# A change to a kernel

A Trainium2 kernel in Tile for eight cores. Each change is traced through the code before it is run; then its result is given, and at the end why.

## The inputs

From the reference program:

~~~python
kernel_name = 'mk_flamingo_gated_d1_seqx_r4_3d3011'
~~~

The reference program's inputs, by name, type and shape, before any split over the cores:

~~~text
x: bfloat16 [4, 512, 512]
ctx_1024: bfloat16 [4, 512, 256]
g_xattn: bfloat16 [1]
g_ffn: bfloat16 [1]
L0_xattn_in_proj_w: bfloat16 [512, 256]
L0_xattn_conv_w: bfloat16 [512, 4]
L0_xattn_conv_b: bfloat16 [512]
L0_xattn_x_proj_w: bfloat16 [48, 512]
L0_xattn_dt_proj_w: bfloat16 [512, 16]
L0_xattn_dt_proj_b: bfloat16 [512]
L0_xattn_A_log: bfloat16 [512, 16]
L0_xattn_D: bfloat16 [512]
L0_ffn_Wr: bfloat16 [32, 512]
L0_ffn_U: bfloat16 [32, 512, 16]
L0_ffn_V: bfloat16 [32, 16, 512]
L0_ffn_attr: bfloat16 [32, 32]
L0_ffn_Wa: bfloat16 [1, 32]
~~~

## The kernel

This version passes the check below.

~~~python
import functools
from types import SimpleNamespace
from concourse import bass, mybir
from concourse.libnrt import (
    TRN2_NUM_CORES_PER_NODE,
    PhysicalAddress,
    get_dma_mask_from_physical,
    logical_to_physical_core_id,
)
from concourse.masks import make_identity
from concourse.kernels.custom_comms.operand import DstId, remote_transfer
F32 = mybir.dt.float32
BF = mybir.dt.bfloat16
ALU = mybir.AluOpType
AF = mybir.ActivationFunctionType
NODE = TRN2_NUM_CORES_PER_NODE
L = 512
NCH = 3
OFF = (0, 256, 384)
WID = (256, 128, 128)
TBS = (128, 64, 64)
N = 16
NH = 4
def input_shard_spec():
    b = ("core_a", "core_b")
    return {
        "x": (b, None, None),
        "ctx_1024": (b, None, None),
        "L0_xattn_dt_proj_w": ("hbm", None),
        "L0_xattn_dt_proj_b": ("hbm",),
        "L0_xattn_A_log": ("hbm", None),
        "L0_xattn_D": ("hbm",),
    }
def _engines(mask, k):
    out, m = 0, 0
    for e in range(16):
        if mask >> e & 1 and m < k:
            out |= 1 << e
            m += 1
    assert m == k, (mask, k)
    return out
@functools.cache
def _plan(node_id_4):
    phys_of = [logical_to_physical_core_id(lg, node_id_4, trn_type="TRN2") for lg in range(NODE)]
    progs = {}
    for lg, ps in enumerate(phys_of):
        base = lg - lg % 8
        rank = lg % 8
        me, mate, root = ps, phys_of[base + (rank ^ 1)], phys_of[base]
        m_mate = get_dma_mask_from_physical(ps, mate)
        e_mate = _engines(m_mate, 8)
        e_self = _engines(get_dma_mask_from_physical(ps, ps) & ~e_mate, 8)
        e_root = _engines(get_dma_mask_from_physical(ps, root), 8)
        progs[ps] = (rank, (me, e_self), (mate, e_mate), (root, e_root))
    return tuple(progs[ph] for ph in range(NODE))
def kernel(tc, ins, outs):
    engines = {mybir.EngineType.PE, mybir.EngineType.Activation, mybir.EngineType.DVE,
               mybir.EngineType.Pool, mybir.EngineType.SP}
    with (
        tc.sbuf_pool(name="const", bufs=1) as cp,
        tc.sbuf_pool(name="work", bufs=6) as wp,
        tc.sbuf_pool(name="small", bufs=2) as sp,
        tc.psum_pool(name="psA", bufs=2) as psA,
        tc.psum_pool(name="psB", bufs=3) as psB,
        tc.psum_pool(name="psY", bufs=1) as psY,
        tc.manual_schedule(engines=engines),
    ):
        _emit(tc, ins, outs[0], cp, wp, sp, psA, psB, psY)
def _emit(tc, ins, out, cp, wp, sp, psA, psB, psY):
    nc = tc.nc
    V, S, G, T, SY = nc.vector, nc.scalar, nc.gpsimd, nc.tensor, nc.sync
    x, ctx = ins["x"], ins["ctx_1024"]
    P = "L0_xattn_"
    n_arms = NODE if _plan(0) == _plan(1) else 4 * NODE
    U32 = mybir.dt.uint32
    def cst(shape, dt, name):
        return cp.tile(shape, dt, name=name)
    def pa(shape, dt=F32):
        return psA.tile(shape, dt, name="pa")
    def pbt(shape, dt=F32):
        return psB.tile(shape, dt, name="pb")
    ctx_s = cst([128, 4, 256], BF, "ctx_s")
    w_s = cst([128, 4, 256], BF, "w_s")
    xp_s = cst([48, 512], BF, "xp_s")
    cw_s = cst([128, 4, 4], BF, "cw_s")
    cb_s = cst([128, 4], BF, "cb_s")
    dtw_s = cst([128, 2, 16], BF, "dtw_s")
    dtb_s = cst([128, 2], BF, "dtb_s")
    al_s = cst([128, 2, 16], BF, "al_s")
    D_s = cst([128, 2], BF, "D_s")
    gx_s = cst([128, 2], BF, "gx_s")
    xz_s = cst([128, 2, 512], BF, "xz_s")
    xr_s = cst([128, NCH, 512], BF, "xr_s")
    U_s = cst([128, 4, 512], BF, "U_s")
    V_s = cst([128, 4, 512], BF, "V_s")
    wr_s = cst([32, 512], BF, "wr_s")
    at_s = cst([32, 32], BF, "at_s")
    wa_s = cst([32, 1], BF, "wa_s")
    scr = nc.dram_tensor("c_rows", [N, L], BF)
    scrB = nc.dram_tensor("b_diag", [128, 4 * 64 * N], BF)
    S.dma_start(out=w_s[:], in_=ins[P + "in_proj_w"][:, :].rearrange("(t p) d -> p t d", p=128))
    SY.dma_start(out=ctx_s[:], in_=ctx[0].rearrange("(t p) d -> p t d", p=128))
    S.dma_start(out=cw_s[:], in_=ins[P + "conv_w"][:, :].rearrange("(t p) k -> p t k", p=128))
    SY.dma_start(out=xp_s[:], in_=ins[P + "x_proj_w"][:, :])
    SY.dma_start(out=dtw_s[:], in_=ins[P + "dt_proj_w"][:, :].rearrange("(t p) k -> p t k", p=128))
    SY.dma_start(out=cb_s[:], in_=ins[P + "conv_b"][:].rearrange("(t p) -> p t", p=128))
    SY.dma_start(out=dtb_s[:], in_=ins[P + "dt_proj_b"][:].rearrange("(t p) -> p t", p=128))
    SY.dma_start(out=al_s[:], in_=ins[P + "A_log"][:, :].rearrange("(t p) k -> p t k", p=128))
    SY.dma_start(out=D_s[:], in_=ins[P + "D"][:].rearrange("(t p) -> p t", p=128))
    warm = cst([128, 512], BF, "warm")
    V.memset(warm[:].bitcast(U32), 0)
    hs = SY.partition_id() % 2
    for t in range(2):
        SY.dma_start(out=xz_s[:, t, :], in_=x[0, bass.ds(hs * 256 + t * 128, 128), :])
    SY.dma_start(out=scrB[:, :].rearrange("p (a f) -> p a f", a=8), in_=warm[:].unsqueeze(1).broadcast_to([128, 8, 512]))
    SY.dma_start(out=wr_s[:], in_=ins["L0_ffn_Wr"][:, :])
    SY.dma_start(out=at_s[:], in_=ins["L0_ffn_attr"][:, :])
    SY.dma_start(out=wa_s[:], in_=ins["L0_ffn_Wa"][:, :].rearrange("o a -> a o"))
    for c in range(NCH):
        SY.dma_start(out=xr_s[:TBS[c], c, :], in_=x[0, bass.ds(hs * TBS[c] + OFF[c], TBS[c]), :])
    Uv = ins["L0_ffn_U"][:, :, :].rearrange("s (t p) r -> p t s r", p=128)
    def load_u(t):
        SY.dma_start(out=U_s[:, t, :].rearrange("p (s r) -> p s r", r=16), in_=Uv[:, t])
    for t in range(4):
        load_u(t)
    ident = cst([128, 128], BF, "ident")
    make_identity(nc, ident[:])
    G.dma_start(out=gx_s[:, 0:1], in_=ins["g_xattn"][:].unsqueeze(0).broadcast_to([128, 1]))
    G.dma_start(out=gx_s[:, 1:2], in_=ins["g_ffn"][:].unsqueeze(0).broadcast_to([128, 1]))
    S.preload_act_table_set("silu_and_others")
    pw = pbt([128, 512])
    for i in range(7):
        T.matmul(pw[:], warm[:, 0:128], warm[:], start=True, stop=True)
    idS = cst([128, 64], BF, "idS")
    G.tensor_tensor(idS[:], ident[:, 0:64], ident[:, 64:128], ALU.add)
    idN = cst([128, 64, NH], BF, "idN")
    G.tensor_copy(idN[:], idS[:].unsqueeze(2).broadcast_to([128, 64, NH]))
    mhalf = cst([128, 2], F32, "mhalf")
    V.memset(mhalf[:], -0.5)
    mone = cst([128, 1], F32, "mone")
    V.memset(mone[:], -1.0)
    eps = cst([128, 1], F32, "eps")
    V.memset(eps[:], 1e-5)
    ncmean = cst([128, 128], BF, "ncmean")
    V.memset(ncmean[:], -1.0 / 512)
    xin = cst([128, 4, 3 + L], BF, "xin")
    V.memset(xin[:, :, 0:3], 0.0)
    Wrc = cst([128, 4, 33], BF, "Wrc")
    V.memset(Wrc[:, :, 32:33], -1.0 / 512)
    big = cst([128, 2], F32, "big")
    V.memset(big[:], 1.0e30)
    hv = V.partition_id() % 2
    hg = G.partition_id() % 2
    Gt0 = cst([128, 8, 512], BF, "Gt0")
    Gt1 = cst([128, 4, 512], BF, "Gt1")
    Gt2 = cst([128, 4, 512], BF, "Gt2")
    Gt = [Gt0[:], Gt1[:], Gt2[:]]
    ctxT = cst([128, 2, 512], BF, "ctxT")
    wT = cst([128, 2, 512], BF, "wT")
    xpT = cst([128, 4, 48], BF, "xpT")
    dtT = cst([16, 2, 128], BF, "dtT")
    W2T = cst([128, 4, 256], BF, "W2T")
    cwf = cst([128, 4, 4], F32, "cwf")
    cbf = cst([128, 4], F32, "cbf")
    cdg = cst([128, 4, 4, 128], BF, "cdg")
    dtbf = cst([128, 2], F32, "dtbf")
    Df = cst([128, 2], F32, "Df")
    tg = cst([128, 2], F32, "tg")
    u = cst([128, 4, L], BF, "u")
    uo = cst([128, 2, L], BF, "uo")
    sz = cst([128, 2, L], BF, "sz")
    xd = cst([N, L], BF, "xd")
    BT = cst([128, 4, N], BF, "BT")
    dgB = cst([128, 4, 2, 64, 8], BF, "dgB")
    dgH = cst([128, 4, 64, NH], BF, "dgH")
    dgG = cst([128, 2, 64, NH], BF, "dgG")
    nA = cst([128, 2, N], F32, "nA")
    delta = cst([128, 2, L], F32, "delta")
    duP = cst([128, 2, 4, 256], BF, "duP")
    G.memset(duP[:].rearrange("p a b c -> p (a b c)").bitcast(U32), 0)
    duT = cst([128, 2, 2, 4, 128], BF, "duT")
    Cb = cst([128, N, L], BF, "Cb")
    mn = cst([128, 2, L], F32, "mn")
    Ddg = cst([128, 2, 128], BF, "Ddg")
    def tr_w(eh):
        q = pa([128, 2, 256], BF)
        for t in range(2):
            for d in range(2):
                T.transpose(q[:, d, t * 128:(t + 1) * 128], w_s[:, 2 * eh + t, d * 128:(d + 1) * 128], ident[:])
        V.tensor_copy(wT[:, :, eh * 256:(eh + 1) * 256], q[:])
    for d in range(2):
        q = pbt([128, 512], BF)
        for t in range(4):
            T.transpose(q[:, t * 128:(t + 1) * 128], ctx_s[:, t, d * 128:(d + 1) * 128], ident[:])
        S.copy(ctxT[:, d, :], q[:])
    tr_w(0)
    G.tensor_copy(cwf[:, 1:4], cw_s[:, 1:4])
    V.tensor_copy(cwf[:, 0:1], cw_s[:, 0:1])
    def mk_cdg(e):
        eng = V if e < 1 else G
        for k in range(4):
            eng.tensor_scalar(cdg[:, e, k, :], ident[:], cwf[:, e, k:k + 1], 1.0, ALU.mult, ALU.mult)
    def in_proj(e):
        q = pbt([128, 512])
        for d in range(2):
            T.matmul(q[:], wT[:, d, e * 128:(e + 1) * 128], ctxT[:, d, :], start=d == 0, stop=d == 1)
        if e == 0:
            S.copy(xin[:, e, 3:], q[:])
        else:
            V.tensor_copy(xin[:, e, 3:], q[:])
    def conv(e):
        q = pbt([128, 512])
        for k in range(4):
            T.matmul(q[:], cdg[:, e, k, :], xin[:, e, k:k + L], start=k == 0, stop=k == 3)
        S.activation(u[:, e, :], q[:], AF.Silu, bias=cbf[:, e:e + 1])
    mk_cdg(0)
    in_proj(0)
    tr_w(1)
    G.tensor_copy(cbf[:], cb_s[:])
    in_proj(1)
    mk_cdg(1)
    mk_cdg(2)
    mk_cdg(3)
    G.tensor_copy(dtbf[:], dtb_s[:])
    G.tensor_copy(Df[:], D_s[:])
    q = pa([128, 4, 48], BF)
    for e in range(4):
        T.transpose(q[:, e, :], xp_s[:, e * 128:(e + 1) * 128], ident[0:48, 0:48])
    S.copy(xpT[:], q[:])
    q = pa([16, 2, 128], BF)
    for e in range(2):
        T.transpose(q[:, e, :], dtw_s[:, e, :], ident[:])
    S.copy(dtT[:], q[:])
    st6 = cst([128, 2, 6], F32, "st6")
    mvz = cst([128, 2, 2], F32, "mvz")
    rz = cst([128, 2], F32, "rz")
    nmz = cst([128, 2], F32, "nmz")
    mrz = cst([128, 2], F32, "mrz")
    sg = cst([128, 2, L], BF, "sg")
    def z_stats(t):
        V.bn_stats(st6[:, t, :], xz_s[:, t, :])
        V.bn_aggr(mvz[:, t, :], st6[:, t, :])
    def z_rstd():
        V.tensor_scalar(rz[:], mvz[:, :, 1], 1e-5, None, ALU.add)
        G.tensor_tensor(rz[:], rz[:], mhalf[:], ALU.pow)
        G.tensor_tensor(mrz[:], mvz[:, :, 0], rz[:], ALU.mult)
        G.tensor_scalar(nmz[:], mrz[:], -1.0, 1.0, ALU.mult, ALU.mult)
    def z_silu(t):
        S.activation(sg[:, t, :], xz_s[:, t, :], AF.Silu, scale=rz[:, t:t + 1], bias=nmz[:, t:t + 1])
    def z_scale(t):
        G.tensor_scalar(sz[:, t, :], sg[:, t, :], tg[:, 0:1], 1.0, ALU.mult, ALU.mult)
    z_stats(0)
    z_stats(1)
    z_rstd()
    in_proj(2)
    conv(0)
    in_proj(3)
    for k in range(2):
        q = pa([128, 2, 256])
        for j in range(2):
            T.matmul(q[:, j, :], xp_s[0:16, (2 * k + j) * 128:(2 * k + j + 1) * 128],
                     dtT[:].rearrange("p a b -> p (a b)"), start=True, stop=True)
        V.tensor_copy(W2T[:, 2 * k:2 * k + 2], q[:])
    S.activation(tg[:], gx_s[:], AF.Tanh)
    z_silu(0)
    conv(1)
    for e in range(2):
        G.tensor_scalar(Ddg[:, e, :], ident[:], Df[:, e:e + 1], 1.0, ALU.mult, ALU.mult)
    conv(2)
    z_silu(1)
    conv(3)
    S.preload_act_table_set("natural_log_exp_and_others")
    pd = {}
    H = [slice(0, 256), slice(256, 512)]
    def dt_mm(e):
        pd[e] = pa([128, L])
        for k in range(3):
            T.matmul(pd[e][:], W2T[:, k, e * 128:(e + 1) * 128], u[:, k, :], start=k == 0, stop=False, skip_group_check=True)
    def dt_mm_last(e):
        for c in range(2):
            T.matmul(pd[e][:, H[c]], W2T[:, 3, e * 128:(e + 1) * 128], u[:, 3, H[c]], start=False, stop=True, skip_group_check=True)
    def sp_min(e, sl, eng=V):
        eng.tensor_scalar(mn[:, e, sl], pd[e][:, sl], dtbf[:, e:e + 1], 60.0, ALU.add, ALU.min)
    def sp_act(e, sl):
        S.activation(mn[:, e, sl], mn[:, e, sl], AF.Exp)
        S.activation(mn[:, e, sl], mn[:, e, sl], AF.Ln, bias=1.0)
    sixty = cst([128, 1], F32, "sixty")
    G.memset(sixty[:], 60.0)
    s_b = cst([128, 2], F32, "s_b")
    G.tensor_scalar(s_b[:], dtbf[:], -1.0, 60.0, ALU.mult, ALU.add)
    def sp_relu(e, sl):
        S.activation(mn[:, e, sl], pd[e][:, sl], AF.Relu, scale=-1.0, bias=s_b[:, e:e + 1])
    def sp_act2(e, sl):
        S.activation(mn[:, e, sl], mn[:, e, sl], AF.Exp, scale=-1.0, bias=sixty[:])
        S.activation(mn[:, e, sl], mn[:, e, sl], AF.Ln, bias=1.0)
    def sp_max(e, sl):
        V.scalar_tensor_tensor(delta[:, e, sl], pd[e][:, sl], dtbf[:, e:e + 1], mn[:, e, sl], ALU.add, ALU.max)
    def mk_du(e, c, eng, hr):
        blk = slice(0, 4) if c is None else slice(2 * c, 2 * c + 2)
        sl = slice(0, L) if c is None else H[c]
        eng.tensor_tensor(
            duP[:, e, blk].rearrange("p i (q k) -> p i q k", k=64)[:, :, 0:4:3, :],
            delta[:, e, sl].rearrange("p (i h k) -> p i h k", h=2, k=64),
            u[:, bass.ds(hr * 2 + e, 1), sl].rearrange("p o (i h k) -> p (o i) h k", h=2, k=64), ALU.mult)
    qT = {}
    def tr_duT(e, c, al=pbt):
        qT[(e, c)] = q = al([128, 2, 2, 128], BF)
        for i in range(2):
            for h in range(2):
                T.transpose(q[:, h, i, :], duP[:, e, 2 * c + i, h * 128:(h + 1) * 128], ident[:])
    def cp_duT(e, c, eng):
        eng(duT[:, e, :, 2 * c:2 * c + 2], qT.pop((e, c))[:])
    def mk_dgH(c):
        for lb in range(2 * c, 2 * c + 2):
            V.tensor_tensor(dgH[:, lb], idN[:], BT[:, lb, 0:NH].unsqueeze(1).broadcast_to([128, 64, NH]), ALU.mult)
    def mk_dgG():
        for lb in range(2):
            G.tensor_tensor(dgG[:, lb], idN[:], BT[:, lb, NH:2 * NH].unsqueeze(1).broadcast_to([128, 64, NH]), ALU.mult)
    def diag(lb, n0, n1):
        if n1 <= NH:
            return dgH[:, lb, :, n0:n1]
        if n1 <= 2 * NH and lb < 2:
            return dgG[:, lb, :, n0 - NH:n1 - NH]
        return dgB[:, lb, n0 // 8, :, n0 % 8:n0 % 8 + n1 - n0]
    dt_mm(0)
    dt_mm_last(0)
    q = pbt([128, 4, N])
    for lb in range(4):
        for e in range(4):
            T.matmul(q[:, lb, :], u[:, e, lb * 128:(lb + 1) * 128], xpT[:, e, 16:32], start=e == 0, stop=e == 3)
    px16 = pbt([N, L])
    for e in range(4):
        T.matmul(px16[:], xpT[:, e, 32:48], u[:, e, :], start=e == 0, stop=e == 3)
    dt_mm(1)
    dt_mm_last(1)
    sp_min(0, H[0])
    sp_act(0, H[0])
    sp_min(0, H[1])
    V.tensor_copy(BT[:], q[:])
    for hf in range(2):
        SY.dma_start(
            out=bass.AP(tensor=scrB, offset=hf * 64 * 4 * 64 * N, ap=[[4 * 64 * N + 8, 64], [512, 8], [1, 8]]),
            in_=BT[hf * 64:(hf + 1) * 64].rearrange("p b (h n) -> p (b h) n", h=2))
    mk_dgH(0)
    S.activation(nA[:], al_s[:], AF.Exp)
    G.tensor_scalar(nA[:], nA[:], -1.0, 1.0, ALU.mult, ALU.mult)
    S.copy(xd[:], px16[:])
    sp_act(0, H[1])
    SY.dma_start(out=scr[:, :], in_=xd[:])
    def ld_diag(lb0, lb1, h):
        SY.dma_start(
            out=dgB[:, lb0:lb1, h].rearrange("p b l n -> p b (l n)"),
            in_=scrB[:, :].rearrange("p (b h f) -> p b h f", b=4, h=2)[:, lb0:lb1, h])
    def ld_c(n0, n1, sl):
        SY.dma_start(out=Cb[:, n0:n1, sl], in_=scr[n0:n1, sl].unsqueeze(0).broadcast_to([128, n1 - n0, sl.stop - sl.start]))
    ld_c(0, 4, H[0])
    ld_diag(0, 2, 1)
    ld_diag(2, 3, 1)
    ld_c(4, 8, H[0])
    ld_c(8, 12, slice(0, 384))
    ld_c(12, N, slice(0, 384))
    ld_diag(3, 4, 1)
    ld_diag(2, 4, 0)
    ld_c(0, 8, H[1])
    ld_c(8, N, slice(384, L))
    sp_max(0, H[0])
    mk_du(0, 0, V, hv)
    mk_dgH(1)
    G.tensor_copy(uo[:], u[:, bass.ds(hg * 2, 2), :])
    mk_dgG()
    for t in range(2):
        z_scale(t)
    SY.dma_start(out=V_s[:], in_=ins["L0_ffn_V"][:, :, :].rearrange("s r h -> (s r) h").rearrange("(t p) h -> p t h", p=128))
    units = [(0, n, 2, 0, 256) for n in range(0, 8, 2)]
    units += [(0, n, 1, 0, 384) for n in range(8, N)]
    units += [(1, n, 2, 0, 256) for n in range(0, N, 2)]
    units += [(0, n, 4, 256, 384) for n in range(0, 8, 4)]
    units += [(1, n, 4, 256, 384) for n in range(0, N, 4)]
    units += [(e, n, 4, 384, 512) for e in range(2) for n in range(0, N, 4)]
    NU = len(units)
    pbs, dAs, hcs = {}, {}, {}
    a0 = cst([128, 2, 2, N], F32, "a0")
    a0h = cst([128, 2, 2, N], BF, "a0h")
    hA = [cst([128, 8 + 8 * e, 256], BF, f"hA{e}") for e in range(2)]
    hD = cst([128, 8, 384], BF, "hD")
    dC = cst([128, 8, 128], F32, "dC")
    fresh = set()
    hC = [[cdg[:].rearrange("p a b c -> p (a b) c"), xin[:].rearrange("p a b -> p (a b)")[:, 0:N * 128].rearrange("p (a b) -> p a b", a=N)],
          [cst([128, N, 128], BF, f"hC1{k}")[:] for k in range(2)]]
    dH = [cst([128, 2, 8, 128], F32, "dH0"), cst([128, 2, N, 128], F32, "dH1")]
    def hid(e, n0, n1, lo):
        if lo > 256 or (lo and (e or n0 < 8)):
            return hC[e][OFF.index(lo) - 1][:, n0:n1, :]
        if e == 0 and n0 >= 8:
            return hD[:, n0 - 8:n1 - 8, :]
        return hA[e][:, n0:n1, :]
    dn = cst([128, 2, 2, N], F32, "dn")
    def carry_dn(e):
        V.tensor_tensor(dn[:, e], nA[:, e, :].unsqueeze(1).broadcast_to([128, 2, N]),
                        delta[:, e, OFF[1]:L:128].unsqueeze(2).broadcast_to([128, 2, N]), ALU.mult)
    def carry_a(e):
        S.activation(a0[:, e], dn[:, e], AF.Exp)
    def carry(e, k, n0, n1):
        lo = 0 if k == 0 or (e == 0 and n0 >= 8) else OFF[1]
        V.tensor_tensor(a0h[:, e, k, n0:n1], a0[:, e, k, n0:n1], hid(e, n0, n1, lo)[:, :, OFF[k + 1] - 1 - lo], ALU.mult)
    def cut_at(e, *cols):
        st = cols[1] - cols[0] if len(cols) > 1 else 1
        S.copy(delta[:, e, cols[0]:cols[-1] + 1:st], big[:, 0:len(cols)])
        fresh.update((e, col) for col in cols)
    def b_mm(i):
        e, n, cnt, lo, hi = units[i]
        w = hi - lo
        pbs[i] = q = pbt([128, 512])
        qv = q[:, 0:cnt * w].rearrange("p (j l) -> p j l", j=cnt)
        for lb in range(lo // 128, hi // 128):
            for h in range(2):
                o = lb * 128 - lo + h * 64
                if cnt == 1:
                    T.matmul(q[:, o:o + 64], duT[:, e, h, lb, :], diag(lb, n, n + 1).rearrange("p l n -> p (l n)"), start=True, stop=True)
                else:
                    T.matmul(qv[:, :, o:o + 64], duT[:, e, h, lb, :], diag(lb, n, n + cnt).rearrange("p l n -> p n l"),
                             start=True, stop=lo == 0, skip_group_check=True)
        if lo:
            T.matmul(qv[:, :, 0], ident[:], a0h[:, e, OFF.index(lo) - 1, n:n + cnt], start=False, stop=True, skip_group_check=True)
    def exps(i):
        e, n, cnt, lo, hi = units[i]
        if lo:
            return
        if cnt == 1:
            dAs[i] = d = wp.tile([128, 512], F32, name="dA", bufs=5)
            S.activation(d[:, 0:hi], delta[:, e, 0:hi], AF.Exp, scale=nA[:, e, n:n + 1])
        else:
            dAs[i] = d = wp.tile([128, 512], F32, name="dA", bufs=5)
            assert e == 0 or (1, 0) in fresh
            for j in range(2):
                S.activation(d[:, H[j]], delta[:, e, H[0]], AF.Exp, scale=nA[:, e, n + j:n + j + 1])
    def exps_hi(e, n):
        assert (e, 384) in fresh and (e == 0 or (e, 256) in fresh)
        S.activation(dH[e][:, :, n, :], delta[:, e, H[1]].rearrange("p (c l) -> p c l", c=2), AF.Exp, scale=nA[:, e, n:n + 1])
    def exps_c2(n):
        assert (0, 384) in fresh
        S.activation(dC[:, n - 8, :], delta[:, 0, OFF[2]:L], AF.Exp, scale=nA[:, 0, n:n + 1])
    def zero0(n):
        V.memset(dH[0][:, 0, n:n + 4, 0], 0.0)
        if n:
            fresh.add((0, 256))
    def scan(i):
        e, n, cnt, lo, hi = units[i]
        q = pbs.pop(i)
        w = hi - lo
        h = hid(e, n, n + cnt, lo).rearrange("p j l -> p (j l)")
        if lo == 0:
            d = dAs.pop(i)[:, 0:cnt * w]
        elif e == 0 and n >= 8:
            d = dC[:, n - 8:n - 4, :].rearrange("p j l -> p (j l)")
        else:
            assert (e, lo) in fresh or i == 20
            d = dH[e][:, OFF.index(lo) - 1, n:n + 4, :].rearrange("p j l -> p (j l)")
        for sl in H if e == 0 and cnt == 2 else [slice(0, cnt * w)]:
            V.tensor_tensor_scan(h[:, sl], d[:, sl], q[:, sl], 0.0, ALU.mult, ALU.add)
    def hcm(i):
        e, n, cnt, lo, hi = units[i]
        w = hi - lo
        hcs[i] = t = wp.tile([128, 512], BF, name="hc", bufs=6)
        G = nc.vector if i in (19, 25, NU - 1) else nc.gpsimd
        G.tensor_tensor(t[:, 0:cnt * w].rearrange("p (j l) -> p j l", j=cnt), hid(e, n, n + cnt, lo), Cb[:, n:n + cnt, lo:hi], ALU.mult)
    pys = {}
    left = {}
    def parts(i):
        e, n, cnt, lo, hi = units[i]
        return [(e, k) for k in range(NCH) if lo <= OFF[k] < hi]
    for i in range(NU):
        for ek in parts(i):
            left[ek] = left.get(ek, 0) + units[i][2]
    done_py = []
    def y_begin(e, c):
        if e == 0:
            t = psY.tile([128, L], F32, name="py0")
            T.matmul(t[:], Ddg[:, e, :], uo[:, e, :], start=True, stop=False, skip_group_check=True)
            for k in range(NCH):
                pys[(0, k)] = t[:, OFF[k]:OFF[k] + WID[k]]
            pys["all"] = t
        else:
            w = WID[c]
            t = psY.tile([128, w], F32, name="py1")
            T.matmul(t[:], Ddg[:, e, :], uo[:, e, OFF[c]:OFF[c] + w], start=True, stop=False, skip_group_check=True)
            pys[(e, c)] = t[:]
    def y_mm(i):
        e, n, cnt, lo, hi = units[i]
        w = hi - lo
        t = hcs.pop(i)
        ek = parts(i)
        for k in ek:
            if k not in pys:
                y_begin(*k)
            left[k] -= cnt
            if left[k] == 0:
                done_py.append(k)
        dst = pys["all"][:, lo:hi] if len(ek) > 1 else pys[ek[0]]
        for j in range(cnt):
            T.matmul(dst, ident[:], t[:, j * w:(j + 1) * w], start=False, stop=left[ek[0]] == 0 and j == cnt - 1, skip_group_check=True)
    y2 = [cst([128, 2, 2, TBS[c]], BF, f"y2_{c}") for c in range(NCH)]
    yr = [cst([128, 4, TBS[c]], BF, f"yr_{c}") for c in range(NCH)]
    o_s = cst([128, NCH, 512], BF, "o_s")
    yc = mn[:, 0, :]
    def y_cp(c):
        assert left[(0, c)] == 0
        S.copy(yc[:, OFF[c]:OFF[c] + WID[c]], pys[(0, c)])
    def y_end0(c):
        sl = slice(OFF[c], OFF[c] + WID[c])
        G.tensor_tensor(
            y2[c][:, :, 0, :], yc[:, sl].rearrange("p (b l) -> p b l", b=2),
            sz[:, 0, sl].rearrange("p (b l) -> p b l", b=2), ALU.mult)
    def y_end(e, c):
        assert left[(e, c)] == 0
        sl = slice(OFF[c], OFF[c] + WID[c])
        V.tensor_tensor(
            y2[c][:, :, e, :], pys[(e, c)].rearrange("p (b l) -> p b l", b=2),
            sz[:, e, sl].rearrange("p (b l) -> p b l", b=2), ALU.mult)
    WrT = cst([128, 4, 32], BF, "WrT")
    UM = cst([128, 512], BF, "UM")
    Uc = cst([128, 4, 512], BF, "Uc")
    awb = cst([128, 32], F32, "awb")
    xrT = cst([128, NCH, 4, 128], BF, "xrT")
    def set_wr():
        q = pa([128, 4, 32], BF)
        for t in range(4):
            T.transpose(q[:, t, :], wr_s[:, t * 128:(t + 1) * 128], ident[0:32, 0:32])
        S.copy(WrT[:], q[:])
    def set_wrc():
        q = pa([128, 4, 32])
        for t in range(4):
            T.matmul(q[:, t, :], ident[:], WrT[:, t, :], start=True, stop=False)
            for k in range(4):
                T.matmul(q[:, t, :], ncmean[:], WrT[:, k, :], start=False, stop=k == 3)
        S.copy(Wrc[:, :, 0:32], q[:])
    um = {}
    def set_um(k):
        if k == 0:
            um["q"] = pa([128, 512])
        for t in range(2 * k, 2 * k + 2):
            T.matmul(um["q"][:], ncmean[:], U_s[:, t, :], start=t == 0, stop=t == 3)
        if k:
            S.copy(UM[:], um["q"][:])
    def set_uc(t):
        V.tensor_tensor(Uc[:, t, :], U_s[:, t, :], UM[:], ALU.add)
    atT = cst([32, 32], BF, "atT")
    def set_at():
        q = pa([32, 32], BF)
        T.transpose(q[:], at_s[:], ident[0:32, 0:32])
        S.copy(atT[:], q[:])
    def set_aw():
        q = pa([128, 32])
        T.matmul(q[:], wa_s[:].broadcast_to([32, 128]), atT[:], start=True, stop=True)
        S.activation(awb[:], q[:], AF.Exp, scale=-1.0)
        S.activation(awb[:], awb[:], AF.Ln, bias=1.0)
        S.activation(awb[:], awb[:], AF.Exp, scale=-1.0)
        G.tensor_scalar(awb[:], awb[:], 0.2, 1.0, ALU.mult, ALU.mult)
    def set_xrT(c):
        tp = TBS[c]
        q = pa([128, 4, 128], BF)
        for t in range(4):
            T.transpose(q[:, t, 0:tp], xr_s[:tp, c, t * 128:(t + 1) * 128], ident[:tp, :tp])
        S.copy(xrT[:, c, :, 0:tp], q[:, :, 0:tp])
    def ffn(c):
        st = {}
        last = c == NCH - 1
        al = pbt if last else pa
        tp = TBS[c]
        def s0a():
            st["ps"] = ps = al([128, 33])[:tp]
            for t in range(4):
                T.matmul(ps, xrT[:, c, t, 0:tp], Wrc[:, t, :], start=t == 0, stop=False, skip_group_check=True)
        def s0b():
            st["px"] = px = psY.tile([128, 512], F32, name="px")[:tp]
            T.matmul(px, ident[:tp, :tp], xr_s[:tp, c, :], start=True, stop=False, skip_group_check=True)
        def s0c():
            if last:
                st["ph"] = psY.tile([128, 512], F32, name="py0")[:tp]
            else:
                st["ph"] = pa([128, 512])[:tp]
            for t in range(4):
                T.matmul(st["ph"], xrT[:, c, t, 0:tp], Uc[:, t, :], start=t == 0, stop=False, skip_group_check=True)
        def s1():
            ps, ph = st["ps"], st["ph"]
            def add_h():
                for t in range(4):
                    T.matmul(ph, yr[c][:, t, :], Uc[:, t, :], start=False, stop=t == 3, skip_group_check=True)
            for t in range(4):
                T.matmul(ps, yr[c][:, t, :], Wrc[:, t, :], start=False, stop=t == 3, skip_group_check=True)
            if c == 1:
                add_h()
                s0b()
            px = st["px"]
            for t in range(4):
                T.matmul(px[:, t * 128:(t + 1) * 128], yr[c][:, t, :], ident[:], start=False, stop=t == 3, skip_group_check=True)
            if c != 1:
                add_h()
        def tile(shape, dt, name, **kw):
            return sp.tile([128] + shape, dt, name=name, **kw)[:tp]
        def s2():
            nm = tile([1], F32, "nm")
            st["m8"] = m8 = tile([8], F32, "m8")
            sd = tile([32], F32, "sd")
            if last:
                S.copy(nm, st["ps"][:, 32:33])
            V.max(m8, st["ps"][:, 0:32])
            V.tensor_scalar(sd, st["ps"][:, 0:32], m8[:, 0:1], None, ALU.subtract)
            if not last:
                S.copy(nm, st["ps"][:, 32:33])
            sq = tile([512], BF, "sq", bufs=1)
            ssq = tile([1], F32, "ssq")
            S.activation(sq, st["px"], AF.Square, bias=nm, accum_out=ssq)
            st["r"] = r = tile([1], F32, "r")
            lv = tile([1], F32, "lv")
            S.activation(lv, ssq, AF.Ln, scale=1.0 / 512, bias=eps[:tp])
            S.activation(r, lv, AF.Exp, scale=-0.5)
            st["ex"] = ex = tile([32], F32, "ex")
            st["Z"] = Z = tile([1], F32, "Z")
            S.activation(ex, sd, AF.Exp, scale=r, accum_out=Z)
            st["rt"] = rt = tile([1], F32, "rt")
            S.activation(rt, r, AF.Copy, scale=tg[:tp, 1:2])
            if c:
                st["x1"] = x1 = tile([512], F32, "x1")
                S.copy(x1, st["px"])
        def s2b():
            st["phs"] = phs = tile([512], BF, "phs", bufs=1)
            S.copy(phs, st["ph"])
        def s3():
            em = tile([32], F32, "em")
            sm = tile([1], F32, "sm")
            V.scalar_tensor_tensor(em, st["ps"][:, 0:32], st["m8"][:, 1:2], st["ex"], ALU.is_ge, ALU.mult, accum_out=sm)
            st["sm"], st["em"] = sm, em
            if c:
                mk_w(em)
                s3b()
            else:
                k1()
                s3b()
                k2()
                k4()
                k5()
                emk = tile([32], F32, "emk")
                V.tensor_scalar(emk, em, st["num"], st["rr"], ALU.mult, ALU.mult)
                mk_w(emk)
        def s3b():
            jk = tile([32], F32, "jk")
            st["ga"] = ga = tile([1], F32, "ga")
            V.scalar_tensor_tensor(jk, st["em"], 1.0, awb[:tp], ALU.mult, ALU.mult, accum_out=ga)
        def mk_w(em):
            st["w"] = w = tile([512], BF, "w")
            for k in range(2 if last else 1):
                ws = H[k] if last else slice(0, 512)
                ns = (ws.stop - ws.start) // 16
                (V if c else G).tensor_tensor(
                    w[:, ws].rearrange("p (s r) -> p s r", r=16),
                    (st["ph"] if c else st["phs"])[:, ws].rearrange("p (s r) -> p s r", r=16),
                    em[:, ws.start // 16:ws.start // 16 + ns].unsqueeze(2).broadcast_to([tp, ns, 16]), ALU.mult)
        def s4():
            if last:
                st["wv"], st["pv"] = [], [(pbt([128, 256])[:tp], H[j]) for j in range(2)]
                for k in range(2):
                    q = pa([128, 2, 128], BF)[:, :, 0:tp]
                    for m in range(2):
                        T.transpose(q[:, m, :], st["w"][:, (2 * k + m) * 128:(2 * k + m + 1) * 128], ident[:tp, :tp])
                    wv = sp.tile([128, 2, 128], BF, name="wv")[:, :, 0:tp]
                    S.copy(wv, q)
                    st["wv"].append(wv)
                return
            q = pa([128, 4, 128], BF)[:, :, 0:tp]
            for m in range(4):
                T.transpose(q[:, m, :], st["w"][:, m * 128:(m + 1) * 128], ident[:tp, :tp])
            st["wv"] = wv = sp.tile([128, 4, 128], BF, name="wv")[:, :, 0:tp]
            S.copy(wv, q)
        def k1():
            st["den"] = den = tile([1], F32, "den")
            V.tensor_scalar(den, st["Z"], 1e-8, st["sm"], ALU.mult, ALU.add)
        def k2():
            st["rd"] = rd = tile([1], F32, "rd")
            V.reciprocal(rd, st["den"])
        def k4():
            st["num"] = num = tile([1], F32, "num")
            V.tensor_scalar(num, st["den"], 0.9, st["ga"], ALU.mult, ALU.add)
        def k5():
            st["rr"] = rr = tile([1], F32, "rr")
            V.tensor_scalar(rr, st["rd"], st["rd"], st["rt"], ALU.mult, ALU.mult)
        def k6():
            st["k"] = k = tile([1], F32, "k")
            V.tensor_tensor(k, st["num"], st["rr"], ALU.mult)
        def s4b():
            wv = st["wv"]
            if last:
                for k in range(2):
                    for pv, sl in st["pv"]:
                        for m in range(2):
                            T.matmul(pv, wv[k][:, m, :], V_s[:, 2 * k + m, sl], start=k == m == 0, stop=k == m == 1, skip_group_check=True)
            elif c:
                pv = pa([128, 512])[:tp]
                for m in range(4):
                    T.matmul(pv, wv[:, m, :], V_s[:, m, :], start=m == 0, stop=m == 3)
                st["pv"] = [(pv, slice(0, 512))]
            else:
                for m in range(4):
                    T.matmul(st["px"], wv[:, m, :], V_s[:, m, :], start=False, stop=m == 3, skip_group_check=True)
        def s5():
            if c == 0:
                S.copy(o_s[:tp, c, :], st["px"])
                return
            for pv, sl in st["pv"]:
                V.scalar_tensor_tensor(o_s[:tp, c, sl], pv, st["k"], st["x1"][:, sl], ALU.mult, ALU.add)
        return SimpleNamespace(**{f.__name__: f for f in (s0a, s0b, s0c, s1, s2, s2b, s3, s4, k1, k2, k4, k5, k6, s4b, s5)})
    with tc.collective(replica_groups=[list(range(8))], shared_outs=[t[:] for t in yr + [Gt0, Gt1, Gt2]], sems=2 * NCH + 1) as cc:
        def send(c):
            for arm in tc.SwitchCoreId([mybir.EngineType.Pool], n=n_arms):
                rank, me, mate, root = _plan(arm.node_id_4 & 1)[arm.pa.phys]
                h = rank % 2
                ts = []
                for (dst, eng), blk in ((me, h), (mate, 1 - h)):
                    pad = PhysicalAddress.from_phys(dst)
                    ts.append(remote_transfer(
                        dst_ids=[DstId(rid=pad.rid, pnc=pad.pnc)], dma_engine_mask=eng,
                        remote_sem=cc.sems[c].sem,
                        src=y2[c][:, blk, :, :], dst=yr[c][:, 2 * h:2 * h + 2, :]))
                cc.remote_dma_fused(ts)
        def recv(c):
            cc.wait_inc(cc.sems[c], 16, acquire=[yr[c][:]])
        def gather(c, parts):
            tp = TBS[c]
            for arm in tc.SwitchCoreId([mybir.EngineType.Pool, mybir.EngineType.SP], n=n_arms):
                rank, me, mate, root = _plan(arm.node_id_4 & 1)[arm.pa.phys]
                pad = PhysicalAddress.from_phys(root[0])
                for sl, sem in parts:
                    cc.remote_dma_fused([remote_transfer(
                        dst_ids=[DstId(rid=pad.rid, pnc=pad.pnc)], dma_engine_mask=root[1],
                        remote_sem=cc.sems[sem].sem,
                        src=o_s[:tp, c, sl], dst=Gt[c][:, rank, sl] if tp == 128 else Gt[c][(rank % 2) * 64:(rank % 2) * 64 + 64, rank // 2, sl])])
                if rank == 0:
                    for sl, sem in parts:
                        cc.wait_inc(cc.sems[sem], 64, acquire=[Gt[c][:, :, sl]])
                        for h in range(2 if tp == 128 else 1):
                            SY.dma_start(
                                out=out[:, OFF[c] + h * 128:OFF[c] + (h + 1) * 128, sl].rearrange("b p f -> p b f"),
                                in_=Gt[c][:, h::2, sl] if tp == 128 else Gt[c][:, :, sl])
        f0, f1, f2 = ffn(0), ffn(1), ffn(2)
        side = {}
        def at(i, fn, *a):
            side.setdefault(i, []).append((fn, a))
        FL = slice(0, 512)
        at(1, sp_relu, 1, FL)
        at(1, sp_act2, 1, FL)
        at(5, sp_max, 1, FL)
        at(5, carry_dn, 1)
        at(3, carry_a, 0)
        at(3, cut_at, 0, 384)
        at(6, mk_du, 1, None, V, hv)
        at(7, tr_duT, 1, 0, pa)
        at(8, cp_duT, 1, 0, S.copy)
        at(8, carry_a, 1)
        at(8, cut_at, 1, 0)
        at(8, cut_at, 1, 256, 384)
        at(9, tr_duT, 1, 1, pa)
        at(10, cp_duT, 1, 1, S.copy)
        for n in range(8):
            at(10 + n, exps_hi, 0, n)
            at(24 + n // 2, exps_c2, 8 + n)
        for n in range(N):
            at(min(17 + n // 2, 23), exps_hi, 1, n)
        at(5, set_wr)
        at(5, set_at)
        at(8, set_wrc)
        at(8, set_aw)
        for c in range(NCH):
            at(11 + 2 * c, set_xrT, c)
        at(12, set_um, 0)
        at(12, set_um, 1)
        for t in range(4):
            at(16 + t // 2, set_uc, t)
        at(20, zero0, 0)
        at(21, zero0, 4)
        at(14, carry, 0, 0, 0, 8)
        at(20, carry, 1, 0, 0, 16)
        at(23, carry, 0, 1, 0, 8)
        at(23, carry, 0, 1, 8, 16)
        at(26, carry, 1, 1, 0, 16)
        at(17, f0.s0a)
        at(18, f0.s0b)
        at(19, f0.s0c)
        at(22, y_end, 1, 0)
        at(22, send, 0)
        at(24, recv, 0)
        at(24, f0.s1)
        at(24, f0.s2)
        at(24, f0.s2b)
        at(25, f0.s3)
        at(26, f0.s4)
        at(26, f1.s0c)
        at(27, f0.s4b)
        at(27, f0.s5)
        at(27, y_end, 1, 1)
        at(27, send, 1)
        at(29, gather, 0, [(FL, 3)])
        at(28, f1.s0a)
        at(29, recv, 1)
        at(29, f1.s1)
        at(30, f1.s2)
        at(31, f1.s3)
        at(32, f1.k1)
        at(33, f1.k2)
        at(33, f2.s0c)
        tr_duT(0, 0)
        cp_duT(0, 0, V.tensor_copy)
        sp_max(0, H[1])
        b_mm(0)
        exps(0)
        carry_dn(0)
        scan(0)
        hcm(0)
        mk_du(0, 1, V, hv)
        b_mm(1)
        exps(1)
        exps(2)
        tr_duT(0, 1)
        cp_duT(0, 1, S.copy)
        b_mm(2)
        exps(3)
        early = (carry, carry_a, zero0, cut_at, cp_duT, exps_hi, exps_c2)
        done = 0
        for i in range(1, NU):
            for k in done_py:
                if k[0] == 0:
                    y_cp(k[1])
                    at(i + 1, y_end0, k[1])
            done_py.clear()
            if i + 3 < NU:
                exps(i + 3)
            for fn, a in side.get(i, ()):
                if fn in early:
                    fn(*a)
            if i + 2 < NU:
                b_mm(i + 2)
            for fn, a in side.get(i, ()):
                if fn not in early:
                    fn(*a)
            scan(i)
            hcm(i)
            lag = 4 if i < 12 else 3 if i < 18 else 1 if i in (20, 26) else 2
            while done <= i - lag:
                y_mm(done)
                done += 1
        f2.s0a()
        f2.s0b()
        y_mm(NU - 2)
        f1.s4()
        y_mm(NU - 1)
        y_end(1, 2)
        send(2)
        f1.k4()
        f1.k5()
        f1.k6()
        f1.s4b()
        f1.s5()
        recv(2)
        gather(1, [(slice(0, 512), 4)])
        f2.s1()
        f2.s2()
        f2.s3()
        f2.k1()
        f2.k2()
        f2.s4()
        f2.k4()
        f2.k5()
        f2.k6()
        f2.s4b()
        f2.s5()
        gather(2, [(H[0], 5), (H[1], 6)])
~~~

## The check

Each version is built for the chip and then run in the instruction-level simulator with its race detector on. The run must end, and the outputs must be finite and agree with the reference within bounds. A version can fail by a data race, a semaphore race, a deadlock, NaN or inf, wrong values, a read of memory that it has not written, or a refusal by the build. The simulator fills memory that was never written with NaN and refuses most reads of bytes that still belong to an earlier tile. Tile gives a tile its slot at its first write; tiles of one tag take their slots in the order in which the code first writes them, while other ready work may be reordered; a deadlock over slots is found when the kernel is built.

## Change 1, to the kernel above

~~~diff
--- before.py
+++ after.py
@@ -789,23 +789,21 @@
         at(22, send, 0)
         at(24, recv, 0)
         at(24, f0.s1)
-        at(24, f0.s2)
-        at(24, f0.s2b)
-        at(25, f0.s3)
-        at(26, f0.s4)
-        at(26, f1.s0c)
-        at(27, f0.s4b)
-        at(27, f0.s5)
-        at(27, y_end, 1, 1)
-        at(27, send, 1)
-        at(29, gather, 0, [(FL, 3)])
-        at(28, f1.s0a)
-        at(29, recv, 1)
-        at(29, f1.s1)
-        at(30, f1.s2)
-        at(31, f1.s3)
-        at(32, f1.k1)
-        at(33, f1.k2)
+        at(25, f0.s2)
+        at(25, f0.s2b)
+        at(26, f0.s3)
+        at(28, f0.s4)
+        at(28, f1.s0c)
+        at(29, f0.s4b)
+        at(29, f0.s5)
+        at(28, y_end, 1, 1)
+        at(28, send, 1)
+        at(31, gather, 0, [(FL, 3)])
+        at(29, f1.s0a)
+        at(30, recv, 1)
+        at(30, f1.s1)
+        at(31, f1.s2)
+        at(33, f1.s3)
         at(33, f2.s0c)
         tr_duT(0, 0)
         cp_duT(0, 0, V.tensor_copy)
@@ -829,7 +827,7 @@
             for k in done_py:
                 if k[0] == 0:
                     y_cp(k[1])
-                    at(i + 1, y_end0, k[1])
+                    at(min(i + 1, NU - 1), y_end0, k[1])
             done_py.clear()
             if i + 3 < NU:
                 exps(i + 3)
@@ -843,17 +841,20 @@
                     fn(*a)
             scan(i)
             hcm(i)
-            lag = 4 if i < 12 else 3 if i < 18 else 1 if i in (20, 26) else 2
+            lag = 4 if i < 12 else 3 if i < 18 else 1 if i in (20, 26) else 3 if i > 27 else 2
             while done <= i - lag:
                 y_mm(done)
                 done += 1
         f2.s0a()
         f2.s0b()
+        y_mm(NU - 3)
         y_mm(NU - 2)
         f1.s4()
         y_mm(NU - 1)
         y_end(1, 2)
         send(2)
+        f1.k1()
+        f1.k2()
         f1.k4()
         f1.k5()
         f1.k6()
~~~

### Trace

1. The diff, hunk by hunk.
 - Side table: `f0.s2`, `s2b`, `s3` move to 25, 25, 26; `f0.s4` and `f1.s0c` to 28; `f0.s4b` and `f0.s5` to 29; `y_end(1,1)` and `send(1)` to 28; `gather(0)` to 31; `f1.s0a` to 29; `recv(1)` and `f1.s1` to 30; `f1.s2` to 31; `f1.s3` to 33. Tags touched: `pa` (2 slots), `px`, `py1`, the `sp` tags; semaphores `cc.sems[1]`, `cc.sems[3]`.
 - `f1.k1` and `f1.k2` leave the loop.
 - `y_end0` is registered at `min(i + 1, NU - 1)`; buffers `yc`, `y2`.
 - `lag` becomes 3 for i > 27; tags `hc`, `py0`, `py1`.
 - Tail: `y_mm(NU - 3)` is added, and `f1.k1`, `f1.k2` follow `send(2)`.

2. Unit numbers. 4 units are 0–3, 8 are 4–11, 8 are 12–19 (e=1, low half), 2 are 20–21, 4 are 22–25, 4 are 26–29 (e=0, columns 384–512), 4 are 30–33. So `NU` = 34 and the loop runs i = 1..33.

3. Does each unit reach `y_mm` exactly once? At i=26 lag 1 retires up to 25, so `done` = 26. At i=27 lag 2 asks for 25: none. At i=28 lag 3 asks for 25: none. Then i=29 retires 26, i=30 27, i=31 28, i=32 29, i=33 30. The tail emits `NU - 3` = 31, 32, 33. No unit is doubled and none lost; `hcs.pop` finds each. `left[(1,2)]` starts at 16 and reaches 0 at `y_mm(33)`, before the assert in `y_end(1, 2)`.

4. Does the longer lag overrun `hc`, `bufs=6`? At i=29 `hcm(29)` is written while 26, 27, 28 are live: four tiles. At i=33 the live ones are 30..33, four again. `hcm(32)` reuses the slot of 26, whose `y_mm` is emitted at i=29. The early part with lag 4 already holds five, so the limit stays clear.

5. Is `y_cp(2)` still emitted? (0,2) is covered only by units 26–29, since units 4–11 have `hi` 384 and `OFF[k] < hi` fails. `y_mm(29)` at the end of i=32 appends (0,2) to `done_py`. At i=33 the loop head runs `y_cp(2)` and then `at(min(34, 33), y_end0, 2)`. That append precedes both `side.get(33, ())` walks of the same trip, so `y_end0(2)` runs in the second walk. Without the `min` it would land at 34 and never run. `y2[2][:, :, 0, :]` is written before `send(2)`.

6. Slot of `py0`, one buffer: `f2.s0c` at 33 takes a new `py0` tile. The last writer of the old one is `y_mm(29)` at 32. Its last reader is `y_cp(2)`, at the head of trip 33, before the side walk that holds `f2.s0c`. `y_end0` reads `yc`, not PSUM. Matmul in `f2.s0c` waits for the ScalarE copy, which waits for `y_mm(29)`, earlier on the same PE queue. No cycle.

7. Slot of `py1`: `y_begin(1,1)` comes at `y_mm(22)`, i=24; its last matmul is `y_mm(25)` at i=26, so the assert in `y_end(1,1)` at 28 holds. `y_begin(1,2)` comes at `y_mm(30)`, i=33, after that read.

8. Slot of `px`: f0 takes it at 18 and reads it last in `f0.s5` at 29. f1 takes it inside `f1.s1` at 30, with `if c == 1: add_h(); s0b()`. f1 reads it in `f1.s2` at 31 (Square and the `x1` copy); f2 takes it after the loop. Each release precedes the next first write. `f0.s4b` adds with `start=False` to px at 29, still before f1's tile; a PE write with `first_mm` clears written bits over its whole bank and quadrants (the Trainium skill, "PSUM — Partial Sum Buffer"), and no such write enters px's bank between 18 and 29.

9. Slots of `pa`, two. f0's `ps` (17) and `ph` (19) fill both. `ph` ends with `s2b` at 25, `ps` with the `em` instruction of `s3` at 26. Is any `pa` written between 19 and 28? The last `set_xrT` is at 15 and `tr_duT` at 7 and 9, so none. At 28, `f0.s4` takes one for q, `f1.s0c` the other for `ph`. At 29 `f1.s0a` waits for q, freed by `S.copy(wv, q)` emitted at 28. From 29 to 33 f1 holds both; `f1.s3` at 33 is the last reader of both (`em` from `ps`, `mk_w` from `ph`). The next `pa` is in `f1.s4`, after the loop. The moved `f1.s3` therefore blocks nobody.

10. Order inside shared indices, by registration. 28: `f0.s4`, `f1.s0c`, `y_end(1,1)`, `send(1)`. 29: `f0.s4b`, `f0.s5`, `f1.s0a`. 30: `recv(1)`, `f1.s1`. 31: `gather(0)`, `f1.s2`. 33: `f1.s3`, `f2.s0c`, `y_end0(2)`. Producers stand ahead: `f1.s1` has `st["ps"]` from 29 and `st["ph"]` from 28. `send(1)` needs `y2[1]` for e=0 as well: (0,1) ends with `y_mm(21)` at 23, `y_cp(1)` at 24, `y_end0(1)` at 25. `o_s` for c=0 is written at 29, before `gather(0)`.

11. Cross-core waits. The old order had `gather(0)` before `recv(1)`; it is now the reverse. Can this close a circle? `recv(1)` needs 16 on `sems[1]`: eight engines from the core itself and eight from its mate, both in `send(1)` at 28, ahead of any core's `recv(1)`. Rank 0 then waits for 64 on `sems[3]`, eight from each of eight cores. A core's `gather(0)` needs `recv(0)` and `recv(1)`, and rank 0's `send(0)` and `send(1)` both precede its wait. No core needs rank 0's later `send(2)` for its `gather(0)`. Even with Pool held on that wait, the circle does not form. The semaphores stay one per chunk, so no different increment can satisfy a wait.

12. Same-core queues: Pool at 30 can hold `hcm(30)` behind `recv(1)`, and PE can hold at `f1.s1`. The mate's `send(1)` depends on `y_end(1,1)`, `y_end0(1)` and `y_mm(25)`, all emitted earlier, so both resume. `f0.s4` on PE waits for `w`, from Pool's `mk_w` at 26, which waits on VectorE and ScalarE work of 25 and 26 only.

13. `psB`, three slots: at trip i the tiles i, i+1, i+2 are held, and the lag does not touch them. After the loop all are scanned; `f2.s0a` takes one and `f2.s4b` two.

14. Moved `k1`, `k2`: `k1` reads `Z` (31) and `sm` (33), `k2` reads `den`; `k4` then reads `den` and `ga`, `k5` reads `rd` and `rt`. All are created before use. The `sp` tags are still written f0, f1, f2, and `w`, `wv`, `x1` keep two slots: `wv` of f1 is read in `f1.s4b` before f2 writes its pair.

15. Weighing. Every moved read keeps its producer ahead of it, every single-buffer tag is released before its next write, and the counts of `y_mm` match. The riskiest place is (0,2) finishing one trip later: `y_cp(2)`, `y_end0(2)` and the new `py0` tile all meet in trip 33. It is closed by `at(min(i + 1, NU - 1), y_end0, k[1])` and by `y_cp` standing at the loop head. The forecast is that the check passes.

Verdict before the run: it passes the check (chance of passing: 93 in 100).

### Result

The version passed the check.

## Why change 1 passed

A near version read memory that it had not written, or went out of bounds:

~~~text
concourse.bass_interp.WorkerFailure: Worker process crashed during simulation: 1 (exit code 1), 2 (exit code 1), 5 (exit code 1), 6 (exit code 1), 7 (exit code 1), 8 (exit code 1)
Worker 1 raised RuntimeError: Attempt to read data for sbuf tensor y2_2_434 (id: 84) accessed memory that's partially uninitialized
(The other workers' errors are in this exception's `raised`, and on stderr.)
~~~

From that version to this one:

~~~diff
--- before.py
+++ after.py
@@ -828,5 +828,5 @@
                 if k[0] == 0:
                     y_cp(k[1])
-                    at(i + 1, y_end0, k[1])
+                    at(min(i + 1, NU - 1), y_end0, k[1])
             done_py.clear()
             if i + 3 < NU:
~~~

The place most likely to break is `y2[2][:, :, 0, :]`, the e=0 half of the last chunk. The longer `lag` puts `y_mm(29)` at i=32 instead of 31, so (0,2) enters `done_py` one trip later and `y_cp(2)` is emitted at the head of i=33. `y_end0(2)` is the only writer of that half. Registered at `i + 1` it would land at index 34, and the loop ends at `NU - 1` = 33.

The line that keeps it right is `at(min(i + 1, NU - 1), y_end0, k[1])`. The entry goes to index 33 before either walk of `side.get(33, ())`, so the second walk emits it, ahead of `send(2)` in the tail.

The near version differs in that line alone. Its message names `y2_2_434` as "partially uninitialized". This fits the code: `y_end(1, 2)` fills the e=1 half, the e=0 half has no writer, and `send(2)` reads both through `src=y2[c][:, blk, :, :]`. The message does not name the reading instruction; `send(2)` is the only printed reader. The rule comes from the code (an entry past the last trip is never emitted) and from the check's refusal of unwritten reads.

On a chip. No chip run of this version is shown, and a pass in the simulator leaves that open.

The trace in hindsight. The forecast was right. Step 5 decided it, naming the skipped index 34 and the line that prevents it; the near version's message bears it out.

Step 11 is false in "needs `recv(0)` and `recv(1)`": of the received tiles, the chunk-0 `o_s` that `gather(0)` sends depends on `yr[0]` alone. Step 12 is false in "Pool at 30 can hold `hcm(30)` behind `recv(1)`": this `wait_inc` executes nothing and holds no engine; later accesses to `yr[1]`, first in `f1.s1`, wait. Neither changes the finding that no circle forms. Both guessed at the behaviour of `wait_inc`. Step 11 also errs in "The semaphores stay one per chunk": each chunk has a slot for its send and another for its gather, and chunk 2's gather has two, 5 and 6. No slot serves two waits, so its conclusion stands.

The result settles the slot doubts on `hc`, `pa`, `px`, `py0` and `py1` for the checker only.

To carry over. When a lag that delays retirement is lengthened near the end of a loop, follow the work registered for a later trip and check that its index still falls inside the loop, or that the tail emits it.
